# A change to a kernel

A Trainium2 kernel in raw Bass. Each change is traced through the code before it is run; then its result is given, and at the end why.

## The inputs

From the reference program:

~~~python
kernel_name = 'mk_adaln_d1_jaxref_r4_66d669'
~~~

The reference program's inputs, by name, type and shape:

~~~text
L0_attn_hidden_states: float32 [16, 512, 256]
L0_attn_Wq: float32 [256, 256]
L0_attn_bq: float32 [256]
L0_attn_Wk: float32 [256, 256]
L0_attn_bk: float32 [256]
L0_attn_Wv: float32 [256, 256]
L0_attn_bv: float32 [256]
L0_attn_dist_emb: float32 [511, 16]
L0_attn_Wo: float32 [256, 256]
L0_attn_bo: float32 [256]
L0_attn_ln_gamma: float32 [256]
L0_attn_ln_beta: float32 [256]
L0_ffn_w_router: float32 [8, 256]
L0_ffn_b_router: float32 [8]
L0_ffn_w_experts: float32 [8, 256, 256]
L0_ffn_b_experts: float32 [8, 256]
L0_c: float32 [16, 256]
L0_wmod: float32 [256, 1536]
~~~

## The kernel

This version passes the check below. Parts that the changes do not touch are left out, as marked.

~~~python
from contextlib import ExitStack
import concourse.bass as bass
from concourse import mybir
F32 = mybir.dt.float32
BF16 = mybir.dt.bfloat16
U32 = mybir.dt.uint32
ALU = mybir.AluOpType
ACT = mybir.ActivationFunctionType
P = 128
NB, S, E = 16, 512, 256
H = 16
D = E // H
M = 256
KC = E // P
TT = S // P
NE = 8
EPS_LN = 1e-5
EPS_ATTN = 1e-12
A_PARTS = (0, 1, 2, 0, 1, 0)
B_PARTS = (0, 0, 0, 1, 1, 2)
ROWS = len(A_PARTS) * D
SD = 3 * D
GB = P // H
NG = NB // GB
LW, RW = 64, 128
LC, RC = S // LW, S // RW
TAB = 2 * S
WIN = LW + RW
RPITCH = S * S + 1024
SA, CA1, GAG, GAB, SB, CB1, GB_ = range(7)
NMOD = 7
def later(engine, semaphore, value):
    if isinstance(value, int) and value <= 0:
        return
    engine.wait_ge(semaphore, value)
def rows_of(parts):
    runs, at = [], 0
    while at < len(parts):
        n = 1
        while at + n < len(parts) and parts[at + n] == parts[at] + n:
            n += 1
        runs.append((at * D, parts[at] * D, n * D))
        at += n
    return runs
A_RUNS, B_RUNS = rows_of(A_PARTS), rows_of(B_PARTS)
def modulation(nc, ins, mod_d, tab_d):
    ctx = ExitStack()
    with ctx:
        def sb(name, shape, dt=F32):
            return ctx.enter_context(nc.sbuf_tensor(name, shape, dt))
        def sem(name):
            return ctx.enter_context(nc.semaphore(name))
# ... lines 53 to 71 left out
        pm = ctx.enter_context(nc.psum_tensor("m_psum", [NB, 3, 512], F32))
# ... lines 73 to 77 left out
        step = sem("m_step")
# ... lines 79 to 82 left out
        with nc.Block() as block:
            @block.sync
            def _(sp):
                sp.dma_start(cT[:], ins["cT"].rearrange("(k p) b -> p k b", p=P)).then_inc(loaded, 16)
                sp.dma_start(eT[:, 0:2 * M - 1], ins["eT"]).then_inc(e_loaded, 16)
                sp.dma_start(wmod[:], ins["wmod"].rearrange("(k p) n -> p k n", p=P)).then_inc(loaded, 16)
                sp.dma_start(gamma[:], ins["gamma"].partition_broadcast(NB)).then_inc(loaded, 16)
                sp.dma_start(beta[:], ins["beta"].partition_broadcast(NB)).then_inc(loaded, 16)
                sp.wait_ge(table_done, 1)
                for row, part in enumerate(B_PARTS):
                    sp.dma_start(tab_d[row * D:(row + 1) * D, :], parts[:, part, :]).then_inc(stored, 16)
                sp.wait_ge(mod_done, 1)
                sp.dma_start(mod_d[:, :, :], mod[:]).then_inc(stored, 16)
                sp.wait_ge(stored, 16 * (len(B_PARTS) + 1))
            @block.scalar
            def _(act_e):
                act_e.wait_ge(loaded, 64)
                nc.scalar.activation(en[:], cT[:], ACT.Exp, scale=-1.0).then_inc(exp_done, 1)
            @block.tensor
            def _(pe):
                pe.wait_ge(silu_done, 1)
                for n in range(3):
                    for k in range(KC):
                        last = nc.tensor.matmul(pm[:, n, :], act[:, k, :], wmod[:, k, n * 512:(n + 1) * 512],
                                                start=(k == 0), stop=(k == KC - 1))
                last.then_inc(mod_product, 1)
            @block.vector
            def _(dve):
                done = [0, 0]
                def then(instruction):
                    done[0] += 1
                    instruction.then_inc(step, 1)
                    dve.wait_ge(step, done[0])
                def then_t(instruction):
                    done[1] += 1
                    instruction.then_inc(t_step, 1)
                    dve.wait_ge(t_step, done[1])
# ... lines 120 to 143 left out
                then(nc.vector.tensor_tensor(dn[:], dn[:], neg[:], ALU.mult))
                then(nc.vector.tensor_tensor(gate[:], up[:], dn[:], ALU.add))
                nc.vector.tensor_copy(mod[:, GB_, :], gate[:, 1, :])
                nc.vector.tensor_tensor(mod[:, GAG, :], gate[:, 0, :], gamma[:], ALU.mult)
                nc.vector.tensor_tensor(mod[:, GAB, :], gate[:, 0, :], beta[:], ALU.mult).then_inc(mod_done, 1)
def inverse_root(nc, then, y, v, root_of, s, t):
    root_of()
    then(nc.vector.reciprocal(y, s))
    then(nc.vector.tensor_tensor(t, y, y, ALU.mult))
    then(nc.vector.tensor_tensor(t, t, v, ALU.mult))
    then(nc.vector.tensor_scalar(t, t, -0.5, 1.5, ALU.mult, ALU.add))
    then(nc.vector.tensor_tensor(y, y, t, ALU.mult))
def projections(nc, ins, mod_d, h_d, qs_d, ks_d, qf_d, v_d, nb=NB):
    ctx = ExitStack()
    with ctx:
        def sb(name, shape, dt=F32):
            return ctx.enter_context(nc.sbuf_tensor(name, shape, dt))
        def ps(name, shape):
            return ctx.enter_context(nc.psum_tensor(name, shape, F32))
        def sem(name):
            return ctx.enter_context(nc.semaphore(name))
# ... lines 165 to 193 left out
        step = sem("a_step")
# ... lines 195 to 212 left out
        with nc.Block() as block:
# ... lines 214 to 244 left out
            def _(pool):
                def load(pair, u):
                    b = 2 * pair + u
                    later(pool, h_done, b - 1)
                    pool.dma_start(x[:, u], x_v[b]).then_inc(x_loaded[u], 16)
                    pool.dma_start(md[:, u], mod_d[b, SA:CA1 + 1, :].partition_broadcast(P)).then_inc(x_loaded[u], 16)
# ... lines 251 to 256 left out
                def modulate(pair, u):
                    b = 2 * pair + u
                    pool.wait_ge(xn_done, b + 1)
                    later(pool, tr_done, b - 1)
                    later(pool, h_stored[u], 16 * pair)
                    nc.gpsimd.tensor_tensor(h[:, u], xn[:, u], md[:, u, 1:2, :].to_broadcast([P, TT, E]),
                                            ALU.mult).then_inc(h_step, 1)
                    pool.wait_ge(h_step, b + 1)
                    nc.gpsimd.tensor_tensor(h[:, u], h[:, u], md[:, u, 0:1, :].to_broadcast([P, TT, E]),
                                            ALU.add).then_inc(h_done, 1)
                for u in range(2):
                    modulate(0, u)
# ... lines 269 to 279 left out
                def turn(pair, u):
                    b = 2 * pair + u
                    pe.wait_ge(h_done, b + 1)
                    later(pe, hT_done, b)
                    for t in range(TT):
                        for c in range(KC):
                            last = nc.tensor.transpose(pT[:, c, t * P:(t + 1) * P], h[:, u, t, c * P:(c + 1) * P],
                                                       ident[:])
                    last.then_inc(tr_done, 1)
                def make_qk(pair, u):
                    b = 2 * pair + u
                    pe.wait_ge(hT_done, b + 1)
                    for i in range(2):
                        later(pe, q32_done, 2 * (b - 1) + i + 1)
                        for c in range(KC):
                            for k in range(KC):
                                last = nc.tensor.matmul(pQ[:, i, c, :], wqk[:, i, k, c * P:(c + 1) * P],
                                                        hT[:, u, k, :], start=(k == 0), stop=(k == KC - 1))
                        last.then_inc(qk_done, 1)
                def make_v(pair, u):
                    b = 2 * pair + u
                    later(pe, vs_done, b)
                    for t in range(TT):
                        for k in range(KC):
                            last = nc.tensor.matmul(pV[:, t, :], hT[:, u, k, t * P:(t + 1) * P], wv[:, k, :],
                                                    start=(k == 0), stop=(k == KC - 1))
                    last.then_inc(v_done, 1)
                def project(pair, u, more=True):
                    make_qk(pair, u)
                    if more:
                        turn(*((pair, 1) if u == 0 else (pair + 1, 0)))
                    make_v(pair, u)
# ... lines 312 to 314 left out
                with pe.Fori(1, nb // 2 - 1) as pair:
                    for u in range(2):
                        project(pair, u)
                for u in range(2):
                    project(nb // 2 - 1, u, more=(u == 0))
            @block.scalar
            def _(act):
                act.wait_ge(w_loaded, 96)
                def take_root(pair, u):
                    b = 2 * pair + u
                    act.wait_ge(root_in, b + 1)
                    nc.scalar.activation(root[:, u], var[:, u], ACT.Sqrt).then_inc(root_out, 1)
                def empty(pair, u):
                    b = 2 * pair + u
                    act.wait_ge(tr_done, b + 1)
                    later(act, v_done, b - 1)
                    nc.scalar.activation(hT[:, u], pT[:], ACT.Copy).then_inc(hT_done, 1)
                def split(pair, u, more=True, more_roots=True):
                    b = 2 * pair + u
                    for i in range(2):
                        act.wait_ge(qk_done, 2 * b + i + 1)
                        later(act, rest_done, 2 * (b - 1) + i + 1)
                        later(act, part0_done, 2 * (b - 1) + i + 1)
                        for c in range(KC):
                            last = nc.scalar.activation(q32[:, i, c, :], pQ[:, i, c, :], ACT.Identity,
                                                        bias=bqk[:, i, c:c + 1])
                        last.then_inc(q32_done, 1)
                        act.wait_ge(q32_done, 2 * b + i + 1)
                        later(act, q_stored[u], 16 * 18 * pair)
                        nc.scalar.activation(part[:, u, i, 0], q32[:, i], ACT.Copy).then_inc(part0_done, 1)
                    if more:
                        empty(*((pair, 1) if u == 0 else (pair + 1, 0)))
                    for i in range(2):
                        if i == 1 and more_roots:
                            take_root(pair + 1, u)
                        act.wait_ge(rest_done, 2 * b + i + 1)
                        nc.scalar.activation(part[:, u, i, 1], rest[:, i], ACT.Copy).then_inc(part1_done, 1)
                take_root(0, 0)
                take_root(0, 1)
                empty(0, 0)
                for u in range(2):
                    split(0, u)
                with act.Fori(1, nb // 2 - 1) as pair:
                    for u in range(2):
                        split(pair, u)
                for u in range(2):
                    split(nb // 2 - 1, u, more=(u == 0), more_roots=False)
            @block.vector
            def _(dve):
                dve.wait_ge(w_loaded, 96)
                NSTEP = 7
                def normalise(pair, u):
                    b = 2 * pair + u
                    count = [0]
                    def then(instruction):
                        count[0] += 1
                        instruction.then_inc(step, 1)
                        dve.wait_ge(step, NSTEP * b + count[0])
                    def root_of():
                        dve.wait_ge(root_out, b + 1)
                    dve.wait_ge(x_loaded[u], 32 * (pair + 1))
                    for t in range(TT):
                        last = nc.vector.bn_stats(st[:, u, t, :], x[:, u, t, :])
                    then(last)
                    nc.vector.memset(tmp[:, u], 0.0)
                    for t in range(TT):
                        last = nc.vector.bn_aggr(mv[:, u, t, :], st[:, u, t, :])
                    then(last)
                    nc.vector.tensor_scalar_add(var[:, u], mv[:, u, :, 1], EPS_LN).then_inc(root_in, 1)
                    inverse_root(nc, then, inv[:, u], var[:, u], root_of, root[:, u], tmp[:, u])
                    later(dve, h_step, b - 1)
                    for t in range(TT):
                        last = nc.vector.tensor_scalar(xn[:, u, t, :], x[:, u, t, :], mv[:, u, t, 0:1],
                                                       inv[:, u, t:t + 1], ALU.subtract, ALU.mult)
                    last.then_inc(xn_done, 1)
                    assert count[0] == NSTEP
                def split(pair, u, more=True):
                    b = 2 * pair + u
                    for i in range(2):
                        dve.wait_ge(part0_done, 2 * b + i + 1)
                        later(dve, part2_done, 2 * (b - 1) + i + 1)
                        nc.vector.tensor_tensor(rest[:, i], q32[:, i], part[:, u, i, 0], ALU.subtract
                                                ).then_inc(rest_done, 1)
                    if more:
                        normalise(pair + 1, u)
                    dve.wait_ge(v_done, b + 1)
                    later(dve, v_stored[u], 16 * pair)
                    for t in range(TT):
                        last = nc.vector.tensor_tensor(vs[:, u, :, t, :], pV[:, t, :].rearrange("p (h d) -> p h d", d=D),
                                                       bv[:].rearrange("p (h d) -> p h d", d=D), ALU.add)
                    last.then_inc(vs_done, 1)
                    for i in range(2):
                        dve.wait_ge(part1_done, 2 * b + i + 1)
                        nc.vector.tensor_tensor(part[:, u, i, 2], rest[:, i], part[:, u, i, 1], ALU.subtract
                                                ).then_inc(part2_done, 1)
                normalise(0, 0)
                normalise(0, 1)
                for u in range(2):
                    split(0, u)
                with dve.Fori(1, nb // 2 - 1) as pair:
                    for u in range(2):
                        split(pair, u)
                for u in range(2):
                    split(nb // 2 - 1, u, more=False)
def distances(nc, tab_d, qs_d, ks_d, r_d, ng=NG):
    ctx = ExitStack()
    with ctx:
        def sb(name, shape, dt=F32):
            return ctx.enter_context(nc.sbuf_tensor(name, shape, dt))
        def sem(name):
            return ctx.enter_context(nc.semaphore(name))
        UNIT = 1024
        QL = UNIT // RW
        KR = UNIT // LW
        NU = LW * RW // UNIT
        LEAD = 3
        NP = 4
        q = [sb(f"d_q{u}", [ROWS, P, LW], BF16) for u in range(2)]
        k = [sb(f"d_k{u}", [ROWS, P, RW], BF16) for u in range(2)]
        win = [sb(f"d_win{u}", [ROWS, WIN], BF16) for u in range(4)]
        r = [sb(f"d_r{u}", [P, LW, RW]) for u in range(2)]
        pq = [ctx.enter_context(nc.psum_tensor(f"d_pq{u}", [P, QL, RW], F32)) for u in range(2)]
        pk = [ctx.enter_context(nc.psum_tensor(f"d_pk{u}", [P, KR, LW], F32)) for u in range(2)]
        q_loaded = [sem(f"d_q_loaded{u}") for u in range(2)]
        k_loaded = [sem(f"d_k_loaded{u}") for u in range(2)]
        win_loaded = [sem(f"d_win_loaded{u}") for u in range(4)]
        q_units = sem("d_q_units")
        k_units = sem("d_k_units")
        q_out = sem("d_q_out")
        k_added = sem("d_k_added")
        r_stored = [[sem(f"d_r_stored{u}_{p}") for p in range(NP)] for u in range(2)]
        RH = RC // 2
        LCP = LC // 2
        NHALF = ng * RH
        with nc.Block() as block:
            @block.gpsimd
            def _(pool):
                def load_k(half, v):
                    later(pool, k_units, NU * (16 * half - 1 + v))
                    for row, stored, rows in A_RUNS:
                        src = ks_d[half // RH, (half % RH) * 2 + v, :, stored:stored + rows, :, :]
                        pool.dma_start(k[v][row:row + rows, :, :].rearrange("r (b h) w -> r b (h w)", b=GB),
                                       src.rearrange("b r h w -> r b (h w)")).then_inc(k_loaded[v], 16)
                def load_q(half, lcp, u):
                    later(pool, k_units, NU * (16 * half + 4 * lcp + 2 * u - 2))
                    for row, stored, rows in A_RUNS:
                        src = qs_d[half // RH, 2 * lcp + u, :, stored:stored + rows, :, :]
                        pool.dma_start(q[u][row:row + rows, :, :].rearrange("r (b h) w -> r b (h w)", b=GB),
                                       src.rearrange("b r h w -> r b (h w)")).then_inc(q_loaded[u], 16)
                    for v in range(2):
                        col = (2 * lcp + u) * LW - ((half % RH) * 2 + v) * RW + S - RW
                        pool.dma_start(win[2 * u + v][:], tab_d[:, bass.ds(col, WIN)]).then_inc(win_loaded[2 * u + v], 16)
                def body(half):
                    load_q(half, 0, 0)
                    load_k(half, 0)
                    load_k(half, 1)
                    load_q(half, 0, 1)
                    with pool.Fori(1, LCP) as lcp:
                        for u in range(2):
                            load_q(half, lcp, u)
                body(0)
                with pool.Fori(1, NHALF) as half:
                    body(half)
            @block.tensor
            def _(pe):
                def q_unit(at, j, n):
                    u, v = j // 2, j % 2
                    if n == 0:
                        pe.wait_ge(q_loaded[u], 16 * len(A_RUNS) * (at + 1))
                        pe.wait_ge(win_loaded[j], 16 * (at + 1))
                    later(pe, q_out, NU * (4 * at + j) + n - 1)
                    for a in range(QL):
                        l = n * QL + a
                        rhs = bass.AP(win[j], l + RW - 1, [[WIN, ROWS], [-1, RW]])
                        last = nc.tensor.matmul(pq[n % 2][:, a, :], q[u][:, :, l], rhs, start=True, stop=True)
                    last.then_inc(q_units, 1)
                def k_unit(at, j, n):
                    v = j % 2
                    if n == 0:
                        pe.wait_ge(k_loaded[v], 16 * len(A_RUNS) * (at // LCP + 1))
                    later(pe, k_added, NU * (4 * at + j) + n - 1)
                    for a in range(KR):
                        c = n * KR + a
                        last = nc.tensor.matmul(pk[n % 2][:, a, :], k[v][:, :, c],
                                                win[j][:, RW - 1 - c:RW - 1 - c + LW], start=True, stop=True)
                    last.then_inc(k_units, 1)
                def chunk(at, j, more=True):
                    for n in range(NU + LEAD):
                        if n < NU:
                            k_unit(at, j, n)
                        if n >= LEAD and more:
                            q_unit(at + (j + 1) // 4, (j + 1) % 4, n - LEAD)
                for n in range(NU):
                    q_unit(0, 0, n)
                for j in range(4):
                    chunk(0, j)
                with pe.Fori(1, NHALF * LCP - 1) as at:
                    for j in range(4):
                        chunk(at, j)
                for j in range(4):
                    chunk(NHALF * LCP - 1, j, more=(j < 3))
            @block.scalar
            def _(act):
                def chunk(i4, j):
                    i = 4 * i4 + j
                    for n in range(NU):
                        act.wait_ge(q_units, NU * i + n + 1)
                        later(act, r_stored[j % 2][n * NP // NU], 16 * (2 * i4 + j // 2))
                        nc.scalar.activation(r[j % 2][:, n * QL:(n + 1) * QL, :], pq[n % 2][:], ACT.Copy).then_inc(q_out, 1)
                for j in range(4):
                    chunk(0, j)
                with act.Fori(1, NHALF * LCP) as i4:
                    for j in range(4):
                        chunk(i4, j)
            @block.vector
            def _(dve):
                def chunk(i4, j):
                    i = 4 * i4 + j
                    dve.wait_ge(q_out, NU * (i + 1))
                    for n in range(NU):
                        dve.wait_ge(k_units, NU * i + n + 1)
                        part = r[j % 2][:, :, n * KR:(n + 1) * KR]
                        nc.vector.tensor_tensor(part, pk[n % 2][:].rearrange("p r l -> p l r"), part, ALU.add
                                                ).then_inc(k_added, 1)
                for j in range(4):
                    chunk(0, j)
                with dve.Fori(1, NHALF * LCP) as i4:
                    for j in range(4):
                        chunk(i4, j)
            @block.sync
            def _(sp):
# ... lines 546 to 559 left out
def attention(nc, qf_d, ks_d, v_d, r_d, cT_d, nb=NB):
    ctx = ExitStack()
    with ctx:
        def sb(name, shape, dt=F32):
            return ctx.enter_context(nc.sbuf_tensor(name, shape, dt))
        def ps(name, shape):
            return ctx.enter_context(nc.psum_tensor(name, shape, F32))
        def sem(name):
            return ctx.enter_context(nc.semaphore(name))
        GH = 4
        CT = P // GH
        U = 2 * GH
        RR = 4
        AHEAD = 2
        BANKS = 3
        SLOTS = 2 * H
        NH, NGR = nb * H, nb * H // GH
        BG = H // GH
        ident = sb("t_ident", [P, P])
        qa = sb("t_qa", [ROWS, 1, SLOTS, S], BF16)
        kb = sb("t_kb", [ROWS, RC, SLOTS, RW], BF16)
        vv = sb("t_v", [P, 2, GH, TT, D])
        r = sb("t_r", [P, RR, TT, S])
        neg = sb("t_neg", [P, TT, S])
        low = sb("t_low", [P, 2, TT])
# ... lines 585 to 600 left out
        BATCH = 16 * (len(A_RUNS) + len(B_RUNS))
        v_loaded = [sem(f"t_v_loaded{i}") for i in range(2)]
        r_loaded = [sem(f"t_r_loaded{i}") for i in range(RR * TT)]
        scored = sem("t_scored")
        added = sem("t_added")
# ... lines 606 to 617 left out
        def bank(j, L):
            return (TT * j + L) % BANKS
        def since(j, L):
            i = TT * j + L
            return BANKS if i >= BANKS else next(k for k in range(1, 2 * BANKS) if (i - k) % (TT * U) % BANKS == i)
        with nc.Block() as block:
            @block.gpsimd
            def _(pool):
                nc.gpsimd.memset(ones[:], 1.0).then_inc(ident_zero, 1)
                nc.gpsimd.memset(ident[:], 0.0).then_inc(ident_zero, 1)
                pool.wait_ge(ident_zero, 2)
                nc.gpsimd.affine_select(out=ident[:], in_=ident[:], compare_op=ALU.not_equal, fill=1.0,
                                        base=0, pattern=[[-1, P]], channel_multiplier=1).then_inc(ident_done, 1)
                def load(pair, u):
                    b = 2 * pair + u
                    g, b8 = b // GB, b % GB
                    for tensor, src, runs in ((qa, qf_d, A_RUNS), (kb, ks_d, B_RUNS)):
                        for row, stored, rows in runs:
                            pool.dma_start(tensor[row:row + rows, :, u * H:(u + 1) * H, :].rearrange("r n h w -> r n (h w)"),
                                           src[g, :, b8, stored:stored + rows, :, :].rearrange("n r h w -> r n (h w)")
                                           ).then_inc(batch_loaded[u], 16)
                def widen(G, par):
                    pool.wait_ge(inverted, G + 1)
                    later(pool, wide_turned, G)
                    narrow = inv[:, par].rearrange("p l j -> p (l j)").unsqueeze(2).to_broadcast([P, TT * GH, CT])
                    nc.gpsimd.tensor_tensor(wide[:], narrow, ones[:].unsqueeze(2).to_broadcast([P, TT * GH, CT]),
                                            ALU.mult).then_inc(widened, 1)
                def store(b, k):
                    pool.wait_ge(ctx_done, BG * b + k + 1)
                    for j in range(GH):
                        row = (GH * k + j) * D
                        pool.dma_start(cT_d[b, row:row + D, :], out[j * CT:j * CT + D, k % 2, :]
                                       ).then_inc(ctx_stored[k % 2], 16)
                def batch(pair, u, more=True):
                    b = 2 * pair + u
                    for k in range(BG):
                        if more or k + 1 < BG:
                            widen(BG * b + k + 1, (k + 1) % 2)
                        if more and k == BG - 1 and (not isinstance(pair, int) or b + 2 < nb):
                            pool.wait_ge(scored, TT * H * (b + 1))
                            load(pair + 1, u)
                        store(b, k)
                for u in range(2):
                    load(0, u)
                widen(0, 0)
                with pool.Fori(0, nb // 2 - 1) as pair:
                    for u in range(2):
                        batch(pair, u)
                for u in range(2):
                    batch(nb // 2 - 1, u, more=(u == 0))
                for par in range(2):
                    pool.wait_ge(ctx_stored[par], 16 * GH * NGR // 2)
            @block.sync
            def _(sp):
                def load_r(g, n, j):
                    for L in range(TT):
                        later(sp, added, TT * (n - RR) + L + 1)
                        sp.dma_start(r[:, j % RR, L, :], r_d[g][n - g * P, L * P:(L + 1) * P, :]
                                     ).then_inc(r_loaded[j % RR * TT + L], 16)
                def load_v(G, b, k):
                    later(sp, weighed, TT * (G - 1))
                    sp.dma_start(vv[:, k % 2].rearrange("p h t d -> p (h t d)"),
                                 v_d[b, :, k * GH:(k + 1) * GH].rearrange("p h t d -> p (h t d)")
                                 ).then_inc(v_loaded[k % 2], 16)
                def heads(g, b, half):
                    for j in range(U):
                        load_r(g, H * b + U * half + j, j)
                        if j % GH == GH - 1:
                            k = (U * half + j) // GH
                            load_v(BG * b + k, b, k)
                for half in range(2):
                    heads(0, 0, half)
                for g in range((nb + GB - 1) // GB):
                    with sp.Fori(max(1, g * GB), min((g + 1) * GB, nb)) as b:
                        for half in range(2):
                            heads(g, b, half)
            @block.tensor
            def _(pe):
                pe.wait_ge(ident_done, 1)
                pe.wait_ge(pc_zero, 1)
                def score(n, j, L, slot):
                    later(pe, added, TT * n + L - since(j, L) + 1)
                    nc.tensor.matmul(p_s[bank(j, L)][:], qa[:, 0, slot, L * P:(L + 1) * P], kb[:, :, slot, :],
                                     start=True, stop=True).then_inc(scored, 1)
                def turn(n, j, L):
                    t = TT * n + L
                    pe.wait_ge(exped, t + 1)
                    before = TT * j + L - since(j, L)
                    later(pe, (even_out, odd_out)[before % 2], TT // 2 * (n - j) + before // 2 + 1)
                    for c in range(TT):
                        last = nc.tensor.transpose(p_t[bank(j, L)][:, c, :], e[:, j % 2, L, c * P:(c + 1) * P], ident[:])
                    last.then_inc(turned, 1)
                def weigh(G, par, c, loads):
                    if c == 0:
                        pe.wait_ge(even_out, TT // 2 * GH * (G + 1))
                        pe.wait_ge(odd_out, TT // 2 * GH * (G + 1))
                        pe.wait_ge(v_loaded[par], 16 * loads)
                        later(pe, ctx_done, G)
                    for j in range(GH):
                        last = nc.tensor.matmul(p_c[j * CT:j * CT + D, :], vv[:, par, j, c, :],
                                                eT[:, par, j, c].rearrange("p l q -> p (l q)"),
                                                start=(c == 0), stop=(c == TT - 1))
                    last.then_inc(weighed, 1)
                def turn_wide(G, L):
                    if L == 0:
                        pe.wait_ge(widened, G + 1)
                        later(pe, wide_out, G)
                    last = nc.tensor.transpose(p_i[:, L * P:(L + 1) * P],
                                               wide[:, L * GH:(L + 1) * GH, :].rearrange("p j w -> p (j w)"), ident[:])
                    if L == TT - 1:
                        last.then_inc(wide_turned, 1)
                def head(step, j):
                    n = U * step + j
                    fixed = isinstance(n, int)
                    for L in range(TT):
                        m, M = n + (L + AHEAD) // TT, (L + AHEAD) % TT
                        if not fixed or m < NH:
                            score(m, (j + (L + AHEAD) // TT) % U, M, m % SLOTS)
                        if not fixed or 1 <= n <= NH:
                            turn(n - 1, (j - 1) % U, L)
                        if L == 3 and (not fixed or 5 <= n < NH + 5):
                            ahead = (j - 5) // GH
                            weigh(2 * step + ahead, ahead % 2, (j - 5) % GH, step + ahead // 2 + 1)
                        if j % GH == 2 and (not fixed or 6 <= n < NH + 6):
                            turn_wide(2 * step + (j - 6) // GH, L)
                pe.wait_ge(batch_loaded[0], BATCH)
                for L in range(AHEAD):
                    score(0, 0, L, 0)
                for step in range(H // U):
                    if step == H // U - 1:
                        pe.wait_ge(batch_loaded[1], BATCH)
                    for j in range(U):
                        head(step, j)
                with pe.Fori(H // U, NH // U - 1) as step:
                    pe.wait_ge(batch_loaded[0], BATCH * ((step + 1) // (SLOTS // U) + 1))
                    pe.wait_ge(batch_loaded[1], BATCH * ((step + 1 + H // U) // (SLOTS // U)))
                    for j in range(U):
                        head(step, j)
                for j in range(U):
                    head(NH // U - 1, j)
                for j in range(GH + 1):
                    head(NH // U, j)
            @block.vector
            def _(dve):
                nc.vector.memset(p_c[:], 0.0).then_inc(pc_zero, 1)
                def add(n, j, L, loads):
                    t = TT * n + L
                    dve.wait_ge(scored, t + 1)
                    dve.wait_ge(r_loaded[j % RR * TT + L], 16 * loads)
                    later(dve, exped, t - TT + 1)
                    nc.vector.memset(tiny[:, L:L + 1], 0.0)
                    nc.vector.tensor_tensor_reduce(out=neg[:, L, :], in0=p_s[bank(j, L)][:], in1=r[:, j % RR, L, :], scale=-0.25,
                                                   scalar=3.0e38, op0=ALU.add, op1=ALU.min,
                                                   accum_out=low[:, j % 2, L:L + 1]).then_inc(added, 1)
                def empty(n, j, L, G):
                    dve.wait_ge(turned, TT * n + L + 1)
                    later(dve, weighed, TT * (G - 1))
                    nc.vector.tensor_copy(eT[:, j // GH, j % GH, :, L, :], p_t[bank(j, L)][:]).then_inc(odd_out, 1)
                def invert(G, par):
                    dve.wait_ge(exped, TT * GH * (G + 1))
                    later(dve, widened, G - 1)
                    nc.vector.reciprocal(inv[:, par], total[:, par]).then_inc(inverted, 1)
                def scale(G, par, stores):
                    dve.wait_ge(weighed, TT * (G + 1))
                    dve.wait_ge(wide_out, G + 1)
                    later(dve, ctx_stored[par], 16 * GH * stores)
                    nc.vector.tensor_tensor(out[:, par, :], p_c[:], wideT[:], ALU.mult).then_inc(ctx_done, 1)
                def head(step, j):
                    n = U * step + j
                    fixed = isinstance(n, int)
                    for L in range(TT):
                        if L == 1 and (not fixed or 2 <= n <= NH + 1):
                            empty(n - 2, (j - 2) % U, 3, 2 * step + (j - 2) // GH)
                        if L == 3 and (not fixed or 1 <= n <= NH):
                            empty(n - 1, (j - 1) % U, 1, 2 * step + (j - 1) // GH)
                        if not fixed or n < NH:
                            add(n, j, L, 2 * step + j // RR + 1)
                        if j % GH == 0 and L == 1 and (not fixed or 4 <= n <= NH):
                            invert(2 * step + j // GH - 1, (j // GH - 1) % 2)
                        if j % GH == 1 and L == 1 and (not fixed or 9 <= n):
                            scale(2 * step + j // GH - 2, j // GH, step - 1)
                for step in range(2):
                    for j in range(U):
                        head(step, j)
                with dve.Fori(2, NH // U) as step:
                    for j in range(U):
                        head(step, j)
                for j in range(GH + 2):
                    head(NH // U, j)
            @block.scalar
            def _(act):
                def exp(n, j, L, G):
                    t = TT * n + L
                    act.wait_ge(added, t + 1)
                    later(act, turned, t - 2 * TT + 1)
                    if L == 0 and j % GH == 0:
                        later(act, inverted, G - 1)
                    nc.scalar.activation(e[:, j % 2, L, :], neg[:, L, :], ACT.Exp, bias=low[:, j % 2, L:L + 1], scale=-1.0,
                                         accum_out=total[:, j // GH, L, j % GH:j % GH + 1]).then_inc(exped, 1)
                def empty(n, j, L, G):
                    act.wait_ge(turned, TT * n + L + 1)
                    later(act, weighed, TT * (G - 1))
                    nc.scalar.activation(eT[:, j // GH, j % GH, :, L, :], p_t[bank(j, L)][:], ACT.Copy).then_inc(even_out, 1)
                def empty_wide(G):
                    act.wait_ge(wide_turned, G + 1)
                    later(act, ctx_done, G)
                    nc.scalar.activation(wideT[:], p_i[:], ACT.Copy).then_inc(wide_out, 1)
                def head(step, j):
                    n = U * step + j
                    fixed = isinstance(n, int)
                    for L in range(TT):
                        if L == 0 and (not fixed or 2 <= n <= NH + 1):
                            empty(n - 2, (j - 2) % U, 2, 2 * step + (j - 2) // GH)
                        if L == 2 and (not fixed or 1 <= n <= NH):
                            empty(n - 1, (j - 1) % U, 0, 2 * step + (j - 1) // GH)
                        if not fixed or n < NH:
                            exp(n, j, L, 2 * step + j // GH)
                        if j % GH == 3 and L == 1 and (not fixed or 7 <= n):
                            empty_wide(2 * step + j // GH - 1)
                for step in range(2):
                    for j in range(U):
                        head(step, j)
                with act.Fori(2, NH // U) as step:
                    for j in range(U):
                        head(step, j)
                for j in range(GH):
                    head(NH // U, j)
def experts(nc, ins, mod_d, h_d, cT_d, out, nb=NB):
    ctx = ExitStack()
    with ctx:
        def sb(name, shape, dt=F32):
            return ctx.enter_context(nc.sbuf_tensor(name, shape, dt))
        def ps(name, shape):
            return ctx.enter_context(nc.psum_tensor(name, shape, F32))
        def sem(name):
            return ctx.enter_context(nc.semaphore(name))
        EP = NE // 2
        ident = sb("e_ident", [P, P])
        wo = sb("e_wo", [P, KC, E])
        bo = sb("e_bo", [P, E])
        wr = sb("e_wr", [P, KC, NE])
        br = sb("e_br", [P, NE])
        we = sb("e_we", [P, KC, NE * E])
        be = sb("e_be", [NE, E])
        number = sb("e_number", [P, NE])
        h = sb("e_h", [P, 2, TT, E])
        x = sb("e_x", [P, 2, TT, E])
        md = sb("e_mod", [P, 2, 4, E])
        gb = sb("e_gb", [P, 2, E])
        cT = sb("e_cT", [P, 2, KC, S])
        hb = sb("e_hb", [P, 2, TT, E])
        xb = sb("e_xb", [P, 2, TT, E])
        a = sb("e_a", [P, TT, E])
        st = sb("e_stats", [P, TT, 6])
        mv = sb("e_mv", [P, TT, 2])
        var = sb("e_var", [P, TT])
        root = sb("e_root", [P, TT])
        inv = sb("e_inv", [P, TT])
        tmp = sb("e_tmp", [P, TT])
        an = sb("e_an", [P, TT, E])
        x1 = sb("e_x1", [P, 2, TT, E])
        h2 = sb("e_h2", [P, TT, E])
        h2T = sb("e_h2T", [P, 2, KC, S])
        lg = sb("e_logits", [P, TT, NE])
        best = sb("e_best", [P, TT, NE])
        at = sb("e_at", [P, TT, NE], U32)
        atf = sb("e_atf", [P, TT, NE])
        first = sb("e_first", [P, TT, NE])
        second = sb("e_second", [P, TT, NE])
        mask = sb("e_mask", [P, 2, TT, NE])
        mT = sb("e_maskT", [NE, TT, P])
        even = sb("e_even", [P, 2, TT, E])
        odd = sb("e_odd", [P, 2, TT, E])
        last_two = sb("e_last_two", [P, 2, TT, 2, E])
        y = sb("e_y", [P, 2, TT, E])
        pT = ps("e_pT", [P, KC, S])
        pA = ps("e_pA", [P, TT, E])
        pX = [ps(f"e_pX{i}", [P, 2, E]) for i in range(EP)]
        pR = pT[:, 0, 0:TT * NE].rearrange("p (t e) -> p t e", t=TT)
        pM = pT[0:NE, 1, :].rearrange("e (t p) -> e t p", t=TT)
        ident_zero = sem("e_ident_zero")
        ident_done = sem("e_ident_done")
        wo_loaded = sem("e_wo_loaded")
        bo_loaded = sem("e_bo_loaded")
        w_loaded = sem("e_w_loaded")
        NW = 16 * 5
        ctx_loaded = [sem(f"e_ctx_loaded{u}") for u in range(2)]
        in_loaded = [sem(f"e_in_loaded{u}") for u in range(2)]
        gb_loaded = [sem(f"e_gb_loaded{u}") for u in range(2)]
        attn_done = sem("e_attn_done")
        sums_done = sem("e_sums_done")
        a_done = sem("e_a_done")
        step = sem("e_step")
# ... lines 911 to 927 left out
        NV = EP - 1
        NY = 4
# ... lines 930 to 935 left out
        def batches(engine, before, each, after):
            before()
            for u in range(2):
                each(0, u)
            with engine.Fori(1, nb // 2 - 1) as pair:
                for u in range(2):
                    each(pair, u)
            each(nb // 2 - 1, 0)
            after()
        with nc.Block() as block:
            @block.sync
            def _(sp):
                def load(pair, u):
                    b = 2 * pair + u
                    later(sp, attn_done, b - 1)
                    sp.dma_start(cT[:, u], cT_d[b].rearrange("(k p) l -> p k l", p=P)).then_inc(ctx_loaded[u], 16)
                    later(sp, sums_done, 2 * (b - 1))
                    sp.dma_start(h[:, u], h_v[b]).then_inc(in_loaded[u], 16)
                    sp.dma_start(x[:, u], x_v[b]).then_inc(in_loaded[u], 16)
                    later(sp, h2_done, b - 1)
                    sp.dma_start(md[:, u], mod_d[b, GAG:CB1 + 1, :].partition_broadcast(P)).then_inc(in_loaded[u], 16)
                def load_gate(pair, u):
                    b = 2 * pair + u
                    later(sp, y_done, b - 1)
                    sp.dma_start(gb[:, u], mod_d[b, GB_, :].partition_broadcast(P)).then_inc(gb_loaded[u], 16)
# ... lines 961 to 976 left out
            def _(pool):
# ... lines 978 to 982 left out
                def sums(pair, u):
                    b = 2 * pair + u
                    pool.wait_ge(in_loaded[u], 48 * (pair + 1))
                    later(pool, a_done, b - 1)
                    later(pool, x1_done, b - 1)
                    nc.gpsimd.tensor_tensor(hb[:, u], h[:, u], bo[:].unsqueeze(1).to_broadcast([P, TT, E]), ALU.add
                                            ).then_inc(sums_done, 1)
                    nc.gpsimd.tensor_tensor(xb[:, u], x[:, u], md[:, u, 1:2, :].to_broadcast([P, TT, E]), ALU.add).then_inc(sums_done, 1)
                def finish(pair, u):
                    b = 2 * pair + u
# ... lines 993 to 996 left out
                    later(pool, y_stored[u], 16 * pair)
                    nc.gpsimd.tensor_tensor(y[:, u], even[:, u], odd[:, u], ALU.add).then_inc(y_step, 1)
                    for i in range(2):
                        pool.wait_ge(y_step, NY * b + i + 1)
                        nc.gpsimd.tensor_tensor(y[:, u], y[:, u], last_two[:, u, :, i, :], ALU.add).then_inc(y_step, 1)
                    pool.wait_ge(y_step, NY * b + 3)
                    nc.gpsimd.tensor_tensor(y[:, u], y[:, u], gb[:, u:u + 1, :].to_broadcast([P, TT, E]), ALU.mult
                                            ).then_inc(y_step, 1)
                    pool.wait_ge(y_step, NY * (b + 1))
                    nc.gpsimd.tensor_tensor(y[:, u], y[:, u], x1[:, u], ALU.add).then_inc(y_done, 1)
                    pool.wait_ge(y_done, b + 1)
                    pool.dma_start(out_v[b], y[:, u]).then_inc(y_stored[u], 16)
                def before():
                    sums(0, 0)
                    sums(0, 1)
                def each(pair, u):
                    if not isinstance(pair, int) or 2 * pair + u + 2 < nb:
                        sums(pair + 1, u)
                    finish(pair, u)
# ... lines 1016 to 1022 left out
                def project(pair, u):
                    b = 2 * pair + u
                    pe.wait_ge(ctx_loaded[u], 16 * (pair + 1))
                    later(pe, bias_out, b)
                    for t in range(TT):
                        for k in range(KC):
                            last = nc.tensor.matmul(pA[:, t, :], cT[:, u, k, t * P:(t + 1) * P], wo[:, k, :],
                                                    start=(k == 0), stop=(k == KC - 1))
                    last.then_inc(attn_done, 1)
                def turn_h2(pair, u):
                    pe.wait_ge(h2_done, 2 * pair + u + 1)
                    later(pe, mT_out, 2 * pair + u)
                    for t in range(TT):
                        for c in range(KC):
                            last = nc.tensor.transpose(pT[:, c, t * P:(t + 1) * P], h2[:, t, c * P:(c + 1) * P], ident[:])
                    last.then_inc(h2_turned, 1)
                def route(pair, u):
                    pe.wait_ge(h2T_out, 2 * pair + u + 1)
                    for t in range(TT):
                        for k in range(KC):
                            last = nc.tensor.matmul(pR[:, t, :], h2T[:, u, k, t * P:(t + 1) * P], wr[:, k, :],
                                                    start=(k == 0), stop=(k == KC - 1))
                    last.then_inc(routed, 1)
                def turn_mask(pair, u):
                    pe.wait_ge(mask_done, 2 * pair + u + 1)
                    for t in range(TT):
                        last = nc.tensor.transpose(pM[:, t, :], mask[:, u, t, :], ident[:])
                    last.then_inc(mask_turned, 1)
                def biases(pair, u):
                    b = 2 * pair + u
                    pe.wait_ge(mT_out, b + 1)
                    pe.wait_ge(a_done, b + 1)
                    for t in range(TT):
                        last = nc.tensor.matmul(pA[:, t, :], mT[:, t, :], be[:], start=True, stop=True)
                    last.then_inc(bias_done, 1)
# ... lines 1058 to 1070 left out
                def before():
                    project(0, 0)
                    pe.wait_ge(w_loaded, NW)
                    turn_h2(0, 0)
                    route(0, 0)
# ... lines 1076 to 1092 left out
                def each(pair, u):
                    body(pair, u)
                def after():
                    body(nb // 2 - 1, 1, more=False)
# ... lines 1097 to 1099 left out
                def take_root(pair, u, i):
                    act.wait_ge(root_in, 2 * (2 * pair + u) + i + 1)
                    nc.scalar.activation(root[:], var[:], ACT.Sqrt).then_inc(root_out, 1)
                def empty(pair, u):
                    b = 2 * pair + u
                    act.wait_ge(h2_turned, b + 1)
                    later(act, x_unit, TT * EP * (b - 1))
                    nc.scalar.activation(h2T[:, u], pT[:], ACT.Copy).then_inc(h2T_out, 1)
                def take_last_two(pair, u, t):
                    b = 2 * pair + u
                    if t == 0:
                        later(act, y_done, b - 1)
                    act.wait_ge(x_unit, EP * (TT * b + t + 1))
                    for i in range(2):
                        last = nc.scalar.activation(last_two[:, u, t, i, :], pX[EP - 1][:, i, :], ACT.Copy,
                                                    scale=mask[:, u, t, NE - 2 + i:NE - 1 + i])
                    last.then_inc(last_two_done, 1)
# ... lines 1117 to 1135 left out
                def before():
                    take_root(0, 0, 0)
                    take_root(0, 0, 1)
                    empty(0, 0)
                batches(act, before, body, lambda: body(nb // 2 - 1, 1, more=False))
            @block.vector
            def _(dve):
                NSTEP = 8
# ... lines 1144 to 1146 left out
                def normalise(src, factor, term, dst, eps, b, i, free, between=lambda: None):
                    count = [0]
                    def then(instruction):
                        count[0] += 1
                        instruction.then_inc(step, 1)
                        dve.wait_ge(step, NSTEP * (2 * b + i) + count[0])
                    def root_of():
                        dve.wait_ge(root_out, 2 * b + i + 1)
# ... lines 1155 to 1169 left out
                    for t in range(TT):
                        last = nc.vector.scalar_tensor_tensor(dst[:, t, :], an[:, t, :], inv[:, t:t + 1], term(t),
                                                              ALU.mult, ALU.add)
                    assert count[0] == NSTEP
                    return last
                def attn_norm(pair, u, between=lambda: None):
                    b = 2 * pair + u
                    dve.wait_ge(attn_done, b + 1)
                    dve.wait_ge(sums_done, 2 * (b + 1))
                    later(dve, h2_done, b)
                    nc.vector.tensor_tensor(a[:], pA[:], hb[:, u], ALU.add).then_inc(a_done, 1)
                    dve.wait_ge(a_done, b + 1)
                    normalise(a, md[:, u, 0, :], lambda t: xb[:, u, t, :], x1[:, u], EPS_ATTN, b, 0,
                              lambda: later(dve, y_done, b - 1), between).then_inc(x1_done, 1)
                def x1_norm(pair, u):
                    b = 2 * pair + u
                    dve.wait_ge(x1_done, b + 1)
                    normalise(x1[:, u], md[:, u, 3, :], lambda t: md[:, u, 2, :], h2, EPS_LN, b, 1,
                              lambda: later(dve, h2_turned, b)).then_inc(h2_done, 1)
                def route(pair, u):
                    b = 2 * pair + u
                    count = [0]
                    def then(instruction):
                        count[0] += 1
                        instruction.then_inc(r_step, 1)
                        dve.wait_ge(r_step, 1 + 7 * b + count[0])
                    dve.wait_ge(routed, b + 1)
                    then(nc.vector.tensor_tensor(lg[:], pR, br[:].unsqueeze(1).to_broadcast([P, TT, NE]), ALU.add))
                    nc.vector.memset(tmp[:], 0.0)
                    for t in range(TT):
# ... lines 1200 to 1208 left out
                    then(nc.vector.tensor_tensor(second[:], num, atf[:, :, 1:2].to_broadcast([P, TT, NE]), ALU.is_equal))
                    then(nc.vector.tensor_tensor(mask[:, u], first[:], second[:], ALU.add))
                    dve.sem_inc(mask_done, 1)
                def combine(pair, u, t, first=0, last_n=NV):
                    b = 2 * pair + u
                    if t == 0 and first == 0:
                        dve.wait_ge(bias_out, b + 1)
                        later(dve, y_step, NY * (b - 2) + 1)
                    for n in range(first, last_n):
                        tile = TT * b + t
                        dve.wait_ge(x_unit, EP * tile + n + 1)
                        m = mask[:, u, t, :]
                        if n:
                            dve.wait_ge(even_step, NV * tile + n)
                        nc.vector.scalar_tensor_tensor(even[:, u, t, :], pX[n][:, 0, :], m[:, 2 * n:2 * n + 1],
                                                       even[:, u, t, :], ALU.mult, ALU.add).then_inc(even_step, 1)
                        if n:
                            dve.wait_ge(odd_step, NV * tile + n)
                            nc.vector.scalar_tensor_tensor(odd[:, u, t, :], pX[n][:, 1, :], m[:, 2 * n + 1:2 * n + 2],
                                                           odd[:, u, t, :], ALU.mult, ALU.add).then_inc(odd_step, 1)
                        else:
                            nc.vector.tensor_scalar(odd[:, u, t, :], pX[n][:, 1, :], m[:, 1:2], None, ALU.mult
                                                    ).then_inc(odd_step, 1)
                def before():
                    attn_norm(0, 0)
                    x1_norm(0, 0)
                    dve.wait_ge(w_loaded, NW)
                    route(0, 0)
                def each(pair, u):
                    nxt = (pair, 1) if u == 0 else (pair + 1, 0)
                    combine(pair, u, 0, 0, 2)
                    attn_norm(*nxt, lambda: combine(pair, u, 0, 2, NV))
                    combine(pair, u, 1)
                    x1_norm(*nxt)
                    combine(pair, u, 2)
                    combine(pair, u, 3, 0, 1)
                    route(*nxt)
                    combine(pair, u, 3, 1, NV)
                def after():
                    for t in range(TT):
                        combine(nb // 2 - 1, 1, t)
                batches(dve, before, each, after)
def program(nc, ins, out):
    def scratch(name, shape, dt=F32):
        return nc.dram_tensor(name, shape, dt, kind="Internal").ap()
# ... lines 1254 to 1268 left out
def kernel(**inputs):
# ... lines 1270 to 1273 left out
    def attn(name):
        return a["L0_attn_" + name]
    def by_d(w):
        return w.reshape(-1, H, D).transpose(0, 2, 1).reshape(-1, E)
# ... lines 1278 to 1288 left out
    for name, array in arrays.items():
        array = np.ascontiguousarray(array)
        maps["in_" + name] = array
        ins[name] = nc.dram_tensor("in_" + name, array.shape, mybir.dt.from_np(array.dtype), kind="ExternalInput").ap()
    out = nc.dram_tensor("out_x", (NB, S, E), F32, kind="ExternalOutput").ap()
# ... lines 1294 to 1296 left out
~~~

## The check

Each version is built for the chip and then run in the instruction-level simulator with its race detector on. The run must end, and the outputs must be finite and agree with the reference within bounds. A version can fail by a data race, a semaphore race, a deadlock, NaN or inf, wrong values, a read of memory that it has not written, or a refusal by the build. The simulator fills memory that was never written with NaN and refuses most reads of bytes that still belong to an earlier tile.

## Change 1, to the kernel above

~~~diff
--- before.py
+++ after.py
@@ -730,14 +730,14 @@
                     n = U * step + j
                     fixed = isinstance(n, int)
                     for L in range(TT):
+                        if L == 0 and (not fixed or 6 <= n < NH + 6):
+                            ahead = (j - 6) // GH
+                            weigh(2 * step + ahead, ahead % 2, (j - 6) % GH, step + ahead // 2 + 1)
                         m, M = n + (L + AHEAD) // TT, (L + AHEAD) % TT
                         if not fixed or m < NH:
                             score(m, (j + (L + AHEAD) // TT) % U, M, m % SLOTS)
                         if not fixed or 1 <= n <= NH:
                             turn(n - 1, (j - 1) % U, L)
-                        if L == 3 and (not fixed or 5 <= n < NH + 5):
-                            ahead = (j - 5) // GH
-                            weigh(2 * step + ahead, ahead % 2, (j - 5) % GH, step + ahead // 2 + 1)
                         if j % GH == 2 and (not fixed or 6 <= n < NH + 6):
                             turn_wide(2 * step + (j - 6) // GH, L)
                 pe.wait_ge(batch_loaded[0], BATCH)
@@ -786,12 +786,12 @@
                     n = U * step + j
                     fixed = isinstance(n, int)
                     for L in range(TT):
+                        if not fixed or n < NH:
+                            add(n, j, L, 2 * step + j // RR + 1)
                         if L == 1 and (not fixed or 2 <= n <= NH + 1):
                             empty(n - 2, (j - 2) % U, 3, 2 * step + (j - 2) // GH)
                         if L == 3 and (not fixed or 1 <= n <= NH):
                             empty(n - 1, (j - 1) % U, 1, 2 * step + (j - 1) // GH)
-                        if not fixed or n < NH:
-                            add(n, j, L, 2 * step + j // RR + 1)
                         if j % GH == 0 and L == 1 and (not fixed or 4 <= n <= NH):
                             invert(2 * step + j // GH - 1, (j // GH - 1) % 2)
                         if j % GH == 1 and L == 1 and (not fixed or 9 <= n):
~~~

### Trace

1. The diff has two hunks, both in `attention`.
 - Hunk 1, PE `head`: `weigh` moves from the end of the `L == 3` trip to the start of `L == 0`. Its guard goes from `5 <= n < NH + 5` to `6 <= n < NH + 6`, and its offset from `j - 5` to `j - 6`. It touches `p_c`, `vv`, `eT`, `weighed`, and its place relative to `score`, `turn` and `turn_wide`.
 - Hunk 2, DVE `head`: `add` moves in front of the two `empty` calls. It touches `p_s`, `neg`, `low`, `r`, `p_t`, `eT`, `added`, `odd_out`.

2. Do the indices of the moved `weigh` still name the same work? Old, at j=7 of step s: `ahead = 2//4 = 0`, c=2, G=2s, loads s+1. New, at j=0 of step s+1: `ahead = -6//4 = -2`, c=2, G=2(s+1)-2=2s, par 0, loads (s+1)-1+1=s+1. These are equal. At j=6 the new call gives ahead 0, c=0; the old one at j=5 gave the same. So each call sits at the start of the next head, with unchanged arguments. On PE only `turn_wide(…, 3)` of heads with j%4==2 now precedes a `weigh`. It writes `p_i` and reads `wide`, which `weigh` does not touch.

3. Does every `weigh` still have a trip? `weighed` rises by 1 per call, and head n handles call n-6.
 - First trips: steps 0 and 1 are unrolled, n=0..15, so calls start at n=6 (call 0).
 - Middle: `pe.Fori(H // U, NH // U - 1)` covers steps 2 to NH/8-2 with no gap, then `head(NH // U - 1, j)` runs n=NH-8..NH-1.
 - Last: `for j in range(GH + 1): head(NH // U, j)` has GH=4, so j=0..4 and n=NH..NH+4. With NH=16*16=256, n ends at 260, which runs call 254.
 - Call 255 needs n=261, that is j=5. The guard `n < NH + 6` admits it, but the loop, which the diff leaves alone, never reaches it.
 In the old code n=260 with offset 5 ran call 255. The new total of `weighed` is 255 instead of 256.

4. Who waits for the 256th increment? DVE ends with `for j in range(GH + 2)`, so j=5, n=261. There `j % GH == 1 and L == 1` holds and `9 <= n`, so `scale(2*32 + 1 - 2, 1, 31)` runs, with G=63. Its first line is `dve.wait_ge(weighed, TT * (G + 1))`, which is 4*64=256. With 255 at most, this wait is never met. The missing call is also the `stop=(c == TT - 1)` matmul of group 63, so its sum is incomplete, but the wait comes before any read of it. `ctx_done` stays at 63. Pool's `store(15, 3)` waits `BG * b + k + 1` = 64 and also stalls.

5. Could hunk 2 stop the run earlier? Take DVE head n, L=1: `add(n, 1)` needs `scored` for (n,1), which PE issues in head n-1 at L=3. Before it PE passes `turn(n-2, 2)`, whose bank predecessor is (n-3,3); DVE emptied that in head n-1, L=1. No cycle there. `add(n, 3)` needs score (n,3), issued in PE head n at L=1, ahead of `turn(n-1, 1)` and `turn(n-1, 2)`. PE reaches it past `turn(n-1, 0)`, which needs (n-2,1) from DVE head n-1. The delayed `empty(n-2, 3)` is needed only by `turn(n-1, 2)`, later on PE. So these waits move forward.

6. Does the added delay upset other counts? `weigh` with c==0 at n=4G+6 waits for `odd_out` through (4G+3,3), emptied in DVE head n-1 at L=1; its `add(n-1, 1)` needs a score from PE head n-2. `add` also waits `exped` for (n-1,L), and that `exp` waits `turned` only for (n-3,L). Both are met. `scale(G)` in head 4G+9, L=1 needs the c=3 call at the start of PE head 4G+9, which is reachable except for the last group.

7. Is a data race possible before the end? `neg` reuse is closed by `later(dve, exped, t - TT + 1)`. `p_t` reuse is closed by the `(even_out, odd_out)` wait in `turn`; DVE still empties in the same order, so those counts keep their meaning. `eT` reuse is closed by `later(dve, weighed, TT * (G - 1))`, and `p_c` by `later(pe, ctx_done, G)` at c==0. `vv` reload waits `weighed` with unchanged numbering.

8. Weighing: the reorder on DVE holds. The dropped last `weigh` holds on every schedule: the run is expected to progress through attention to group 63, then stop with DVE waiting for `weighed` 256 against 255 and Pool waiting behind it. The forecast is a hang.

Verdict before the run: it deadlocks (chance of passing: 2 in 100).

### Result

The version deadlocked.

~~~text
DeadlockException: Deadlock detected!
simulate(): machine quiescent with 5 timeline(s) still parked — deadlock:
  The program has branches, so an instruction said to be still to come may never run.
  Core 0: DVE is stuck at I-9345 (EventSemaphore, just before kernel.py:784): t_weighed (Sem186) is 255 and must be >= 256. Everything found on this core that adds to it has run; PE I-8510 (Matmult, kernel.py:717) is the last in program order.
  Core 0: PL is stuck at I-5392 (DMACopy, kernel.py:649): t_ctx_done (Sem191) is 63 and must be >= 64. DVE I-9346 (TensorTensor, kernel.py:784) would add 1, but comes 1 instruction after I-9345, where DVE is stuck.
  Core 0: ACT is stuck at I-9979 (EventSemaphore, just before kernel.py:1102): barrier_Pool_Activation_PE_DVE_SP_release (Sem97) is 0 and must be >= 1. PL I-9988 (EventSemaphore, just before kernel.py:978) would add 4, but comes 8 instructions after I-5392, where PL is stuck; 1 more instruction would add to it.
  Core 0: PE is stuck at I-9981 (EventSemaphore, just before kernel.py:1029): barrier_Pool_Activation_PE_DVE_SP_release (Sem97) is 0 and must be >= 1. PL I-9988 (EventSemaphore, just before kernel.py:978) would add 4, but comes 8 instructions after I-5392, where PL is stuck; 1 more instruction would add to it.
  Core 0: SP is stuck at I-9985 (EventSemaphore, just before kernel.py:961): barrier_Pool_Activation_PE_DVE_SP_release (Sem97) is 0 and must be >= 1. PL I-9988 (EventSemaphore, just before kernel.py:978) would add 4, but comes 8 instructions after I-5392, where PL is stuck; 1 more instruction would add to it.
~~~

## Trying a fix

Steps 3 and 4 found this fault: `t_weighed` at 255 against 256 is call 255 of `weigh`, due at n=261. The repair must supply that call on PE, so its closing loop needs j=5; `t_ctx_done` 63 and the barrier waits follow from it.

~~~diff
--- before.py
+++ after.py
@@ -756,5 +756,5 @@
                 for j in range(U):
                     head(NH // U - 1, j)
-                for j in range(GH + 1):
+                for j in range(GH + 2):
                     head(NH // U, j)
             @block.vector
~~~

The added `head(32, 5)` has n=261 and issues only `weigh` with G=63, par=1, c=3, loads=32, bringing `weighed` to 256; guards exclude score, turn and `turn_wide`. Its operands were awaited at c=0 in n=258. DVE's `scale(63)` and Pool's last store can then finish. The remaining risk is a race in the part after attention's old stopping point; the stages after it are unchanged, so this weighs little. Chance of passing: 95 in 100.

The patched version passed the check.

The patched version passed, so the simulator confirms that the missing call was the fault; it was not run on a chip. The patch cures it by adding one closing head and gives up no part of the change. The pass covers the two hunks together. No other loop needs mending: ACT's `range(GH)` and DVE's `range(GH + 2)` already cover their last trips.

## Why change 1 failed

A wait is met only when the increments of its semaphore add up to the count it names, and a drain loop must run on for as many heads as its deepest call lags. That comes from the code and the message. Before the change `weigh` lagged five heads, so `for j in range(GH + 1):` just reached its last call. A chip would hang too: no 256th increment exists in the program, and the Trainium skill's page on debugging hangs lists unsatisfiable semaphore waits as a cause (not run).

The trace in hindsight. The forecast was right; steps 3 and 4 decided it. Step 5 has false words. "is needed only by `turn(n-1, 2)`": by `since`, when head n-1 has j=0 the value for i=1 is 2, so `turn(n-1, 1)` waits for (n-2,3); `weigh` at c==0 counts it too, as step 6 says. "whose bank predecessor is (n-3,3)": when head n-2 has j=0, `since` for i=2 is 5, giving (n-3,1). "which needs (n-2,1) from DVE head n-1": when head n-1 has j=0, `since` for i=0 is 2, giving (n-2,2), which ACT empties. None of these makes a cycle. Step 2's "only `turn_wide(…, 3)`" overlooks the `batch_loaded` waits that open a PE step: they now precede the `weigh` of j=0 too, but the loads they wait for need only earlier calls. The patched version keeps both the DVE reorder and the delayed `weigh`, and its pass settles those doubts in the simulator for the two together.

To carry over. When a call inside a software-pipelined head is delayed by one or more heads, check that the final drain loop still reaches the call's last index, and compare the total of its semaphore with the largest value any engine waits for.
